# A change to a kernel

A Trainium2 kernel in raw Bass. Each change is traced through the code before it is run; then its result is given, and at the end why.

## The inputs

The reference program's inputs, by name, type and shape:

~~~text
x: float32 [8, 256, 256]
ctx_1024: float32 [8, 256, 256]
mask_BxS2_bf1: bool [8, 256]
L0_attn_w_cq: float32 [256, 96]
L0_attn_g_qnorm: float32 [96]
L0_attn_w_dq_nope: float32 [96, 512]
L0_attn_w_dq_rope: float32 [96, 1024]
L0_attn_w_ckv: float32 [256, 32]
L0_attn_g_kvnorm: float32 [32]
L0_attn_w_dk_nope: float32 [32, 512]
L0_attn_w_dv: float32 [32, 512]
L0_attn_w_krope: float32 [256, 64]
L0_attn_w_imp: float32 [256, 1]
L0_attn_w_selk: float32 [256, 1536]
L0_attn_w_selv: float32 [256, 512]
L0_attn_w_wink: float32 [256, 1536]
L0_attn_w_winv: float32 [256, 512]
L0_attn_w_gate: float32 [256, 3]
L0_attn_w_proj: float32 [512, 256]
L0_xattn_Wq: float32 [256, 256]
L0_xattn_bq: float32 [256]
L0_xattn_Wk: float32 [256, 256]
L0_xattn_bk: float32 [256]
L0_xattn_Wv: float32 [256, 256]
L0_xattn_bv: float32 [256]
L0_xattn_Wo: float32 [256, 256]
L0_xattn_bo: float32 [256]
L0_ffn_W1: float32 [8, 256, 1024]
L0_ffn_b1: float32 [8, 1024]
L0_ffn_W2: float32 [8, 1024, 256]
L0_ffn_b2: float32 [8, 256]
L0_ffn_Wr: float32 [256, 8]
L0_ffn_br: float32 [8]
~~~

## The kernel

This version passes the check below. Parts that the changes do not touch are left out, as marked.

~~~python
from contextlib import ExitStack
import numpy as np
import concourse.bass as bass
from concourse import mybir
F32 = mybir.dt.float32
F32R = mybir.dt.float32r
BF16 = mybir.dt.bfloat16
U8 = mybir.dt.uint8
ALU = mybir.AluOpType
ACT = mybir.ActivationFunctionType
AX = mybir.AxisListType.X
P = 128
NB, T, C = 8, 256, 256
NT = T // P
NC = C // P
NH = 16
HD = 32
QK = 3 * HD
HW = NH * HD
QL, KL = 96, 32
KEEP = 64
RP = 2 * HD
PA = QL + KL + RP + 3
XD = 16
SLOTS = 8
NE, HID = 8, 1024
# ... lines 27 to 33 stand in the diff
NCH = NTOK // CH
LOW, HIGH = -3.0e38, 3.0e38
MASK_FILL = -1.0e8
BREATHERS = (5, 9, 14)
HEAD_START = 2
VECTOR_TURNS = (1, 5, 9, 13, 14, 15)
VALUE_STEPS = ((7, 11, 15, 19), (8, 12, 16, 19))
LATE_TURNS = (1, 3, 5, 7, 9, 11, 13, 14, 15)
LATE_SCORES = (0, 2, 0, 2, 0, 2, 0, 2)
ATT_SCALE = 1.0 / float(np.sqrt(np.float32(QK)))
X_SCALE = 1.0 / float(np.sqrt(np.float32(XD)))
# ... lines 45 to 51 stand in the diff
PT_SLOTS = 8
PR_SLOTS = 4
QUAD = 4
CUT = 9
PRIMED = 1
def prime(eng, sems):
    for s in sems:
        eng.sem_inc(s, PRIMED)
class Signal:
    def __init__(self, sem, per, base=0):
        self.sem, self.per, self.base = sem, per, base
    def at(self, i, k):
        return i * self.per + (k + self.base)
class BankPlan:
    def __init__(self, full, free):
        self.full, self.free = full, free
        self.place, self.count, self.ahead = {}, {}, {}
    def add(self, name, bank, ahead=False):
        assert ahead or not self.ahead.get(bank), (name, bank)
        self.place[name] = (bank, self.count.get(bank, 0), ahead)
        self.count[bank] = self.count.get(bank, 0) + 1
        self.ahead[bank] = self.ahead.get(bank, 0) + ahead
    def bank(self, name):
# ... lines 75 to 88 left out
    def __init__(self, sem, per=0, i=0):
        self.sem, self.per, self.i, self.n = sem, per, i, 0
    def step(self):
        self.n += 1
        return self.sem
# ... lines 94 to 99 left out
def interleave(main, side):
    for n, _ in enumerate(main):
# ... lines 102 to 106 left out
def block_plan(full, free):
    plan = BankPlan(full, free)
    for h in range(NH):
        for half in range(2):
            if h >= HEAD_START:
                plan.add(("s", h, half), f"S{2 * (h % 2) + half}")
        for half in range(2):
            plan.add(("pT", h, half), f"T{half}")
# ... lines 115 to 132 left out
    for n, name in enumerate((
            "first", "imp", ("kw", 0, "a"), ("kw", 0, "b"), ("kw", 0, "n"), "gate",
# ... lines 135 to 137 left out
            "pos", ("v1", 0), "xsel", ("v1", 1), ("ks", "ab"), ("ks", "nv"))):
        plan.add(name, FRONT_BANKS[n % len(FRONT_BANKS)], ahead=True)
    for n, name in enumerate((("ksT", 0), ("ksT", 1))):
        plan.add(name, ("X", "T1")[n % 2], ahead=True)
    for h in range(HEAD_START):
        for half in range(2):
            plan.add(("s", h, half), f"S{2 * (h % 2) + half}", ahead=True)
    return plan
EARLY = 3
LINE = 64
def placed(nc, ctx, name, shape, dt=F32):
    gap = -(-(-nc.sbuf_base // 32) * 32) % LINE
    if gap:
        ctx.enter_context(nc.sbuf_tensor(f"{name}_gap", [P, gap // 4], F32))
    return ctx.enter_context(nc.sbuf_tensor(name, shape, dt))
class Shared:
    def __init__(self, nc, ctx):
        base = -(-nc.sbuf_base // 32) * 32
        ctx.enter_context(nc.sbuf_tensor("arena", [P, 30208], F32))
        def put(name, at, shape, dt=F32):
            return nc.alloc_sbuf_tensor_at(name, shape, dt, offset=base + at)
        self.w_qd = put("w_qd", 0, [P, 4, HW])
        self.w_kw = put("w_kw", 8192, [P, NC, 3, HW])
        self.w_ks = put("w_ks", 20480, [P, NC, 3, HW])
        self.w_vw = put("w_vw", 32768, [P, NC, HW])
        self.w_vs = put("w_vs", 36864, [P, NC, HW])
        self.x_hi = put("x_hi", 0, [P, NC, NTOK], F32R)
        self.x_lo = put("x_lo", 16384, [P, NC, NTOK], F32R)
        self.big = put("big", 32768, [P, 2, TILES * NE * NE])
        self.rot = put("rot", 40960, [P, 2, NH, P])
        self.qT = put("qT_sb", 57344, [P, NH, T])
# ... lines 169 to 175 stand in the diff
        self.small = put("small", 90112, [P, 6, TILES * NE])
        self.turned = put("turned", 94208, [NE, NTOK])
        self.b2 = put("b2_sb", 32768, [P, NE, C])
        self.b1 = put("b1_sb", 102400, [P, NE, NHT])
        self.rt = put("route_t", 102656, [P, NE, TILES])
        self.lower8 = put("lower8", 103168, [P, NE, NE])
        self.st = put("st2", 103424, [P, TILES, 6])
        self.mv = put("mv2", 103808, [P, TILES, 2])
        self.ve = put("ve2", 103936, [P, TILES])
        self.rstd = put("rstd2", 104000, [P, TILES])
        self.half = put("half2", 104064, [P, TILES])
        self.x2 = put("x2", 104448, [P, TILES, C])
        def sb(name, shape, dt=F32):
            return placed(nc, ctx, name, shape, dt)
        self.ident = sb("ident", [P, P])
        self.r_raw = sb("r_raw", [P, NC, NE])
        self.r_hi = sb("r_hi", [P, NC, NE], F32R)
        self.r_lo = sb("r_lo", [P, NC, NE], F32R)
        self.b_r = sb("b_r", [P, NE])
class HandOver:
    def __init__(self, banks, rows_done, split_hi, split_lo):
        self.banks, self.rows_done, self.split_hi, self.split_lo = banks, rows_done, split_hi, split_lo
def attention_stage(nc, outer, block, sh, w):
    ctx = ExitStack()
    with ctx:
        def sb(name, shape, dt=F32):
            return placed(nc, ctx, name, shape, dt)
# ... lines 203 to 207 left out
        def ps(name):
            return pst[plan.bank(name)]
# ... lines 210 to 243 left out
        cs_up = sb("cs_up", [P, 2, HD])
        cs_turned = sb("cs_turned", [P, 2, T])
        ident = sh.ident
        upper = sb("upper", [P, P])
        ones = sb("ones", [P, P])
        cmask = sb("cmask", [P, 2 * P])
        tie = sb("tie", [P, NT, T])
        count = sb("count", [P, KEEP])
        halves = sb("halves", [P, 4])
        xin = sb("xin", [P, NT, C])
        cin = sb("cin", [P, NT, C])
        mrow = sb("mrow", [P, T], U8)
        xT = sb("xT_sb", [P, NC, T])
        cT = sb("cT_sb", [P, NC, T])
        x1T = cT
        pa = sb("pa", [P, NT, PA])
        xres = sb("xres", [P, NT, C])
        lat = sb("lat", [P, NT, QL])
        k1r = sb("k1r", [P, NT, P])
        ktmp = sb("ktmp", [P, 4, NT, HD])
        latT = sb("latT_sb", [P, 2, T])
        sq = ktmp[:, :, :, :].rearrange("p k t d -> p (k t d)")[:, 0:QL]
        ss = sb("ss", [P, 4])
        rs = sb("rs", [P, 4])
# ... lines 268 to 278 stand in the diff
        rot, qT, kT, v1, vw, vs = sh.rot, sh.qT, sh.kT, sh.v1, sh.vw, sh.vs
        sm = sb("sm", [P, 2, SW])
        pr = sb("pr", [P, PR_SLOTS, SW])
        pT = sb("pT_sb", [P, PT_SLOTS // 2, 1024])
        pT_rot = rot[:, :, :, :].rearrange("p u h d -> p (u h d)").rearrange("p (k n) -> p k n", n=1024)
        def turned(h):
# ... lines 285 to 290 stand in the diff
        pTx = pT_flat[:, 0:PT_SLOTS * NT * T].rearrange("p (k n) -> p k n", k=PT_SLOTS)
        cmp1 = sb("cmp1", [P, NT, T])
        cmp2 = sb("cmp2", [P, NT, T])
        pieces = rot[:, :, :, :].rearrange("p u h d -> p u (h d)").rearrange("p u (s n) -> p u s n", s=4)
        def split4(row):
            return row.rearrange("p (b t n) -> p b t n", b=2, t=NT)
        def strip_part(k):
            if k < 3:
                at = NT * T + k * (HW // PR_SLOTS)
                return pr[:, :, at:at + HW // PR_SLOTS].rearrange("p (b t) n -> p b t n", b=2)
            return split4(rt3[:, :])
        def rot_part(k, n):
            if k < 3:
                at = NT * T + k * (HW // PR_SLOTS)
                part = pr[0:n, :, at:at + HW // PR_SLOTS]
                return part.rearrange("p a (h d) -> p a h d", d=HD)
            return rt3[0:n, :].rearrange("p (a h d) -> p a h d", a=PR_SLOTS, d=HD)
        nmx = sb("nmx", [P, 2, 6])
        den = sb("den", [P, 2, 6])
        rden = sb("rden", [P, 2, 6])
        oT = sb("oT", [P, 4, T])
        x1 = sb("x1", [P, NT, C])
        st = sb("st", [P, NT, 8])
# ... lines 314 to 322 left out
        s_const = sem("consts_done")
# ... lines 324 to 348 left out
        pv_done = Signal(sem("pv_done"), 2 * NH)
# ... lines 350 to 367 left out
        UNITS = [("kw", 0), ("kw", 1), ("q", 0), ("q", 1), ("ks", 0)]
        def unit_rows(u):
            kind, t = UNITS[u]
            return (rot[0:KEEP, u % 2, :, :], KEEP) if kind == "ks" else (rot[:, u % 2, :, :], P)
        def landed(eng, u, i):
            eng.wait_ge(moved[u].sem, moved[u].at(i + 1, 0))
        def unit_fill(u, c):
            kind, t = UNITS[u]
            return ("ks", "nv" if c == "n" else "ab") if kind == "ks" else (kind, t, c)
        def unit_part(u, c):
            kind, t = UNITS[u]
            return slice(0, P) if kind != "ks" else slice(KEEP, 2 * KEEP) if c == "b" else slice(0, KEEP)
# ... lines 380 to 382 left out
        def _(sp):
            n = 0
            def load(dst, src, signal):
                nonlocal n
                n += 1
                sp.dma_start(dst, src, allow_slow_non_contiguous=True).then_inc(signal, 16)
# ... lines 389 to 392 left out
            load(w_first[:, :, PA - 3:PA], w["gate"].rearrange("(c p) n -> p c n", p=P), w_first_in)
            load(w_imp[:, :, 0:1], w["imp"].rearrange("(c p) n -> p c n", p=P), w_first_in)
            load(stage[:, 0:NH * QL], w["dq_nopeT"].rearrange("n h c -> n (h c)"), w_absorb_in)
            load(stage[:, NH * QL:NH * QL + HW], w["dkT"].rearrange("n h c -> n (h c)"), w_absorb_in)
# ... lines 397 to 401 left out
            load(cs_up[KEEP:2 * KEEP, 0, :], w["cos"][0:KEEP], w_table_in)
            load(cs_up[KEEP:2 * KEEP, 1, :], w["sin"][0:KEEP], w_table_in)
# ... lines 404 to 408 left out
            for dst, name in ((wx_q, "xqT"), (wx_k, "xkT"), (wx_v, "xvT"), (wx_o, "xoT")):
                load(dst[:, :, :], w[name].rearrange("(c p) n -> p c n", p=P), w_late_in)
# ... lines 411 to 419 left out
            def move(i, u, part):
                kind, half = UNITS[u]
                for j in range(STRIPS):
                    dst = slice(HD * part, HD * part + HD)
                    heads_ = slice(4 * j + 2 * half, 4 * j + 2 * half + 2)
                    to = kT[dst, heads_, KEEP:KEEP + T] if kind == "kw" else qT[dst, heads_, :]
# ... lines 426 to 446 left out
                    sp.wait_ge(plan.full_sem("xsel"), plan.after("xsel", i + 1))
                    sp.sem_inc(s_pass, 1)
                    sp.wait_ge(xres_sb.sem, xres_sb.at(i + 1, 1))
                    sp.sem_inc(s_pass, 1)
                    sp.dma_start(xin[:, :, :], x_rows[2:NB][i]).then_inc(x_in.sem, 16)
            load_ctx(0, 0)
            moves(0)
            sp.wait_ge(plan.full_sem("xsel"), plan.after("xsel", 0))
            sp.wait_ge(xres_sb.sem, xres_sb.at(0, 1))
            sp.dma_start(xin[:, :, :], x_rows[1]).then_inc(x_in.sem, 16)
            for i in range(NB - 2):
                turn(i, True)
            turn(NB - 2, False)
            sp.wait_ge(pv_done.sem, pv_done.at(NB - 1, NH))
            sp.dma_start(sh.w_raw[:, 0:2, :], w["W1"].rearrange("e (c p) h -> e p c h", p=P)[0]).then_inc(s_raw0, 16)
            sp.dma_start(sh.w_raw[:, 2:4, :].rearrange("p a (b d) -> p (a b) d", d=C),
                         w["W2"].rearrange("e (t p) d -> e p t d", p=P)[0]).then_inc(s_raw0, 16)
            sp.dma_start(sh.b1[:, :, :], w["b1"]).then_inc(s_raw0, 16)
            sp.wait_ge(s_raw0, 48)
        @block.gpsimd
        def _(pool):
            prime(pool, [rope_out.sem])
            ch = Chain(s_const)
# ... lines 470 to 475 stand in the diff
            pool.affine_select(out=upper[:, :], in_=ones[:, :], compare_op=ALU.is_ge, fill=0.0,
                               base=0, pattern=[[1, P]], channel_multiplier=-1).then_inc(ch.step(), 1)
            pool.memset(cmask[:, :], 0.0).then_inc(ch.step(), 1)
            pool.memset(tie[:, :, :], 1.0).then_inc(ch.step(), 1)
            pool.memset(k1r[:, :, :], 0.0).then_inc(ch.step(), 1)
            pool.iota(count[:, :], pattern=[[1, KEEP]], base=1, channel_multiplier=0,
                      allow_small_or_imprecise_dtypes=True).then_inc(ch.step(), 1)
            pool.wait_ge(ch.sem, ch.value())
            pool.affine_select(out=cmask[:, P:2 * P], in_=cmask[:, P:2 * P], compare_op=ALU.is_ge,
                               fill=LOW, base=0, pattern=[[-1, P]], channel_multiplier=1).then_inc(ch.step(), 1)
            for t in range(NT):
                pool.affine_select(out=tie[:, t, :], in_=tie[:, t, :], compare_op=ALU.is_gt,
                                   fill=0.0, base=P * t, pattern=[[-1, T]], channel_multiplier=1).then_inc(ch.step(), 1)
            assert ch.n == CONSTS
            def front(i):
                for _ in range(3):
                    yield
                pool.wait_ge(sumsq.sem, sumsq.at(i, 1))
                pool.tensor_tensor(rs[:, :], ss[:, :], halves[:, :], ALU.pow).then_inc(rms_sb.sem, 1)
                def rope_sums(u):
                    rows_, n = unit_rows(u)
                    if u >= 2:
                        landed(pool, u - 2, i)
# ... lines 499 to 514 left out
                    for g in range(2):
                        half = slice(2 * g, 2 * g + 2)
                        pool.tensor_tensor(x2_[:, half], r[1][:, half], r[3][:, half], ALU.add
# ... lines 518 to 524 left out
            def normalise(i, h):
                pool.wait_ge(rden_sb.sem, rden_sb.at(i, h + 1))
                for n, (half, off, width, m, q, br) in enumerate(SEG):
                    p_ = pr[:, h % PR_SLOTS, SEG_AT[n]:SEG_AT[n] + width]
                    last = pool.tensor_tensor(p_, p_, rden[:, h % 2, n:n + 1].to_broadcast([P, width]),
# ... lines 530 to 542 left out
            def cross(i, following):
# ... lines 544 to 560 left out
                def split_weights(piece, cols, done):
                    pool.wait_ge(s_split0_hi, piece + 1)
                    ins = pool.tensor_tensor(sh.w_lo0[:, piece, cols], sh.w_raw[:, piece, cols],
                                             sh.w_hi0[:, piece, cols].bitcast(F32), ALU.subtract)
# ... lines 565 to 574 left out
                for k in range(3, CUT):
                    if following is not None:
                        head_step(following, k)
                    elif k in (3, 4):
# ... lines 579 to 597 left out
        def _(act):
# ... lines 599 to 603 left out
            act.wait_ge(s_const, CONSTS)
            def evacuate(i, name, dst, src, scale=None):
                act.wait_ge(plan.full_sem(name), plan.after(name, i))
                if scale is None:
                    ins = act.copy(dst, src)
                else:
                    ins = act.activation(dst, src, ACT.Copy, scale=scale)
                ins.then_inc(plan.free_sem(name), 1)
                return ins
            def front(i):
# ... lines 614 to 626 left out
                def absorbed(t):
                    f = ("q", t, "c")
                    evacuate(i, f, pieces[:, t, 3, :], ps(f)[:, :])
                def values_out(name, t, dst, scale):
                    evacuate(i, (name, t), dst[:, t, :], ps((name, t))[:, :], scale)
                yield
                evacuate(i, "first", pa[:, :, :],
# ... lines 634 to 642 left out
                act.activation(gl[:, 3:6], gl[:, 0:3], ACT.Exp, bias=gl[:, 6:7], scale=1.0 / T,
                               accum_out=gl[:, 7:8]).then_inc(gate_exp.sem, 1)
                yield
                nope(1)
                yield
                act.wait_ge(gate_done.sem, gate_done.at(i, 1))
                values_out("vw", 0, vw, gate[:, 2:3])
                yield
                values_out("vw", 1, vw, gate[:, 2:3])
                yield
                yield
                nope(2)
                absorbed(0)
                yield
                if i:
                    act.wait_ge(plan.free_sem("proj"), plan.after("proj", i - 1))
                act.copy(xres[:, :, :], xin[:, :, :]).then_inc(xres_sb.sem, 1)
                yield
                nope(3)
                absorbed(1)
                yield
                yield
                values_out("v1", 0, v1, gate[:, 0:1])
                yield
                yield
                values_out("v1", 1, v1, gate[:, 0:1])
# ... lines 669 to 675 stand in the diff
                         ps(("ksT", 0))[0:QK, :].rearrange("p (h t) -> p h t", h=8))
            def heads_out(i, name, g):
                act.wait_ge(pv_done.sem, pv_done.at(i, NH + 8 * g + 8 if name == "ox" else 4 * g + 4))
                act.copy(oT[:, g, :], ps((name, g))[:, 0:T]).then_inc(plan.free_sem((name, g)), 1)
            def exps(i, h):
                if h >= PR_SLOTS:
                    act.wait_ge(plan.full_sem(("pT", h - PR_SLOTS, 1)), plan.after(("pT", h - PR_SLOTS, 1), i))
                elif not first_row(i):
                    f = ("pxT", NH + h - PR_SLOTS)
                    act.wait_ge(plan.full_sem(f), plan.after(f, i - 1))
                for n, (half, off, width, m, q, br) in enumerate(SEG):
                    if n in (0, 3):
                        masked = ("s", h, half)
                        act.wait_ge(plan.free_sem(masked), plan.after(masked, i))
                    a = SEG_AT[n]
                    last = act.activation(pr[:, h % PR_SLOTS, a:a + width], sm[:, h % 2, a:a + width], ACT.Exp,
                                          bias=nmx[:, h % 2, n:n + 1], scale=-1.0,
                                          accum_out=den[:, h % 2, n:n + 1])
                last.then_inc(exp_done.sem, 1)
            def turn_probs(i, h):
                f = ("pT", h, 1)
                if h >= PT_SLOTS:
# ... lines 698 to 704 stand in the diff
                if k < NH:
                    exps(i, k)
                if k >= 4 and (k - 4) % 4 == 3:
                    heads_out(i, "o", (k - 4) // 4)
            def heads(i):
                for k in range(CUT, NH + 4):
                    head_step(i, k)
                    if k >= NH - 1:
                        yield
            def cross(i, following):
                act.wait_ge(ctx_turned.sem, ctx_turned.at(i, 1))
                act.copy(cT[:, :, :], ps("ctxT")[:, :].rearrange("p (c t) -> p c t", c=NC)
                         ).then_inc(plan.free_sem("ctxT"), 1)
                yield
                yield
                evacuate(i, "x1T", x1T[:, :, :], ps("x1T")[:, :].rearrange("p (c t) -> p c t", c=NC))
                yield
                act.wait_ge(qx_done.sem, qx_done.at(i, 1))
                for b in range(NC):
                    for a in range(2):
                        ins = act.activation(qx[:, a, b, :], ps("qx")[:, T * b:T * b + T], ACT.Identity,
                                             bias=bq2[:, a, b:b + 1], scale=parity[:, a:a + 1])
                        ins.then_inc(qx_sb.sem, 1)
# ... lines 728 to 730 left out
                def exps_x(h):
# ... lines 732 to 736 left out
                    for q in range(NT):
                        last = act.activation(prx[:, h % PR_SLOTS, T * q:T * q + T], smx[:, h % 2, T * q:T * q + T],
                                              ACT.Exp, bias=nmx[:, h % 2, q:q + 1], scale=-1.0,
                                              accum_out=den[:, h % 2, q:q + 1])
                    last.then_inc(exp_done.sem, 1)
                def turn_probs_x(h):
                    if on_vector(i, h):
                        return
                    if h >= PT_SLOTS:
                        act.wait_ge(pv_done.sem, pv_done.at(i, NH + h - PT_SLOTS + 1))
# ... lines 747 to 764 left out
            def split_high(piece):
                act.copy(sh.w_hi0[:, piece, :], sh.w_raw[:, piece, :]).then_inc(s_split0_hi, 1)
# ... lines 767 to 775 left out
            def expert_front():
# ... lines 777 to 780 left out
                def scores_out(j):
                    f = ("route", j)
                    act.wait_ge(late.full_sem(f), late.after(f, 0))
                    act.copy(sh.turned[:, CH * j:CH * j + CH], pst[late.bank(f)][0:NE, :]
# ... lines 785 to 808 left out
        def _(dve):
            dve.memset(pst["T1"][:, :], 0.0).then_inc(s_wide, 1)
            dve.wait_ge(s_const, CONSTS)
            dve.tensor_reduce(group8[:, :], ident[:, :].rearrange("p (g d) -> p g d", d=XD), AX, ALU.add
# ... lines 813 to 827 left out
            def front(i):
                c = Chain(s_front, FRONT_STEPS, i)
                def rope_products(u, k):
# ... lines 831 to 840 left out
                    for m in range(2):
                        w_ = m if k == 0 else 1 - m
                        if u < 4:
                            table = cs_turned[:, w_, :].rearrange("p (t n) -> p t n", t=NT).unsqueeze(1).to_broadcast(
                                [P, 2, NT, P])
                            dst = strip_part(2 * k + m)
                        else:
                            table = cs_up[KEEP:2 * KEEP, w_:w_ + 1, :] if k == 1 else cs[0:n, w_, t:t + 1, :]
                            table = table.unsqueeze(1).to_broadcast([n, PR_SLOTS, NH // PR_SLOTS, HD])
                            dst = rot_part(2 * k + m, n)
                        if k == 0:
                            dve.wait_ge(rope_out.sem, rope_out.at(i, 2 * u - 1 + m if u else 0))
                        ins = dve.tensor_tensor(dst, src, table, ALU.mult)
# ... lines 854 to 857 left out
                        elif m == 1 and u < 4:
# ... lines 859 to 862 left out
                def own_scores():
                    dve.wait_ge(plan.free_sem("imp"), plan.after("imp", i))
                    for t in range(NT):
                        dve.tensor_tensor_reduce(out=cmp1[:, t, 0:P], in0=srow[:, P * t:P * t + P], in1=ident[:, :],
                                                 scale=1.0, scalar=0.0, op0=ALU.mult, op1=ALU.add,
                                                 accum_out=scol[:, t:t + 1]).then_inc(c.step(), 1)
                    dve.wait_ge(c.sem, c.value())
                def beaten_by(t):
                    dve.tensor_scalar(cmp1[:, t, :], srow[:, :], scol[:, t:t + 1], 0.0, ALU.is_gt, ALU.add,
                                      accum_out=above[:, t:t + 1]).then_inc(c.step(), 1)
                    dve.scalar_tensor_tensor(cmp2[:, t, :], srow[:, :], scol[:, t:t + 1], tie[:, t, :],
                                             ALU.is_equal, ALU.mult, accum_out=level[:, t:t + 1]).then_inc(c.step(), 1)
# ... lines 875 to 882 left out
                for t in range(NT):
                    dve.tensor_tensor_reduce(out=sq[:, 0:QL], in0=pa[:, t, 0:QL], in1=pa[:, t, 0:QL],
                                             scale=1.0, scalar=0.0, op0=ALU.mult, op1=ALU.add,
                                             accum_out=ss[:, t:t + 1]).then_inc(c.step(), 1)
                    dve.wait_ge(c.sem, c.value())
                    dve.tensor_tensor_reduce(out=sq[:, 0:KL], in0=pa[:, t, QL:QL + KL],
                                             in1=pa[:, t, QL:QL + KL],
                                             scale=1.0, scalar=0.0, op0=ALU.mult, op1=ALU.add,
# ... lines 891 to 902 left out
                dve.wait_ge(plan.full_sem("gate"), plan.after("gate", i))
                dve.tensor_copy(gl[:, 0:3], ps("gate")[:, 0:3]).then_inc(plan.free_sem("gate"), 1)
                dve.wait_ge(plan.free_sem("gate"), plan.after("gate", i))
# ... lines 906 to 911 left out
                for n, (v, f) in enumerate(((xa, cos), (xa, sin), (xb, sin), (xb, cos))):
# ... lines 913 to 931 left out
                dve.tensor_scalar(gate[:, 0:3], gl[:, 3:6], gl[:, 6:7], None, ALU.mult
# ... lines 933 to 946 left out
                dve.tensor_tensor(rank[:, :], above[:, :], level[:, :], ALU.add).then_inc(c.step(), 1)
                dve.wait_ge(c.sem, c.value())
                dve.tensor_scalar(sel[:, :], rank[:, :], float(KEEP), None, ALU.is_lt).then_inc(sel_sb.sem, 1)
# ... lines 950 to 954 left out
                dve.wait_ge(plan.full_sem("pos"), plan.after("pos", i))
                dve.tensor_copy(pos[:, :], ps("pos")[:, 0:NT]).then_inc(plan.free_sem("pos"), 1)
                dve.wait_ge(plan.free_sem("pos"), plan.after("pos", i))
                for t in range(NT):
                    dve.tensor_scalar(pick[:, t, :], count[:, :], pos[:, t:t + 1], sel[:, t:t + 1],
# ... lines 960 to 965 left out
                dve.tensor_copy(xselT[:, :, :],
                                ps("xsel")[:, 0:NC * KEEP].rearrange("p (c k) -> p c k", c=NC)
# ... lines 968 to 976 left out
                dve.tensor_copy(kT[:, 8:16, 0:KEEP],
# ... lines 978 to 985 left out
            def scores(i, h):
                if h >= 2 or not first_row(i):
                    dve.wait_ge(exp_done.sem, exp_done.at(i, h - 1))
                for n, (half, off, width, m, q, br) in enumerate(SEG):
                    f = ("s", h, half)
# ... lines 991 to 993 left out
                    a = SEG_AT[n]
                    ins = dve.tensor_tensor_reduce(
                        out=sm[:, h % 2, a:a + width], in0=ps(f)[:, off:off + width],
                        in1=cmask[:, m:m + width], scale=-ATT_SCALE, scalar=HIGH, op0=ALU.add, op1=ALU.min,
# ... lines 998 to 1000 left out
            def turn_probs(i, h):
                f = ("pT", h, 0)
                dve.wait_ge(plan.full_sem(f), plan.after(f, i))
                if h >= PT_SLOTS:
                    dve.wait_ge(pv_done.sem, pv_done.at(i, h - PT_SLOTS + 1))
                elif h == PT_SLOTS // 2 and not first_row(i):
                    dve.wait_ge(pv_done.sem, pv_done.at(i, 0))
                dve.tensor_copy(turned(h)[:, 0:512], ps(f)[:, :]).then_inc(plan.free_sem(f), 1)
# ... lines 1009 to 1042 left out
            def normalise(i, k, done):
                dve.wait_ge(rstd_sb.sem, rstd_sb.at(i, k))
                for t in range(NT):
                    dst = x1[:, t, :] if k == 1 else sh.x2[:, NT * i + t, :]
                    last = dve.tensor_scalar(dst, x1[:, t, :], mv[:, t, 0:1], rstd[:, t:t + 1],
                                             ALU.subtract, ALU.mult)
                last.then_inc(done.sem, 1)
            def cross(i, following):
# ... lines 1051 to 1078 left out
                def scores_x(h):
# ... lines 1080 to 1083 left out
                    for q in range(NT):
                        ins = dve.tensor_tensor_reduce(
                            out=smx[:, h % 2, T * q:T * q + T], in0=pst[turns.bank(f)][:, T * q:T * q + T],
                            in1=fill, scale=-X_SCALE, scalar=HIGH, op0=ALU.add, op1=ALU.min,
                            accum_out=nmx[:, h % 2, q:q + 1])
                    ins.then_inc(turns.free_sem(f), 1)
                def turn_probs_x(h):
# ... lines 1091 to 1094 left out
                    if h >= PT_SLOTS:
                        dve.wait_ge(pv_done.sem, pv_done.at(i, NH + h - PT_SLOTS + 1))
                    dve.tensor_copy(pTx[:, h % PT_SLOTS, :], pst[turns.bank(f)][:, :]).then_inc(turns.free_sem(f), 1)
                for h in range(NH + 4):
# ... lines 1099 to 1108 left out
                    elif following is not None and h == NH + 2:
# ... lines 1110 to 1112 left out
                    elif following is not None and h >= NH:
# ... lines 1114 to 1158 left out
        def _(pe):
            for banks in (plan, late):
                prime(pe, [*banks.full.values(), *banks.free.values()])
            def mm(out, lhsT, rhs, start=True, stop=True):
                return pe.matmul(out, lhsT, rhs, start=start, stop=stop)
            def absorb():
                pe.wait_ge(w_absorb_in, 16 * N_ABSORB)
                for n, h in enumerate(STRIP_HEADS):
                    last = mm(pst["S0"][0:QL, HD * n:HD * n + HD], stage[:, QL * h:QL * h + QL],
# ... lines 1168 to 1170 left out
            pe.wait_ge(s_const, CONSTS)
# ... lines 1172 to 1178 left out
            def product(i, name, m, n, lhs, rhs):
                pe.wait_ge(plan.free_sem(name), plan.before(name, i))
                ks = len(lhs)
                for k in range(ks):
                    last = mm(ps(name)[0:m, 0:n], lhs[k], rhs[k], k == 0, k == ks - 1)
# ... lines 1184 to 1186 left out
            def turn_x(i):
# ... lines 1188 to 1190 left out
                for c in range(NC):
                    for t in range(NT):
                        last = pe.transpose(pst["O"][:, T * c + P * t:T * c + P * t + P], xin[:, t, P * c:P * c + P],
                                            ident[:, :])
                last.then_inc(x_turned.sem, 1)
            def front(i):
                def turn_selected():
                    rows_, n = unit_rows(4)
                    pe.wait_ge(sel_nope.sem, sel_nope.at(i, 1))
                    for g in range(2):
# ... lines 1201 to 1204 left out
                        for k in range(8):
                            last = pe.transpose(ps(f)[0:QK, n * k:n * k + n], rows_[:, 8 * g + k, 0:QK],
                                                ident[0:n, 0:n])
                        last.then_inc(plan.full_sem(f), 1)
                def turned_product(name, weights, moving):
                    pe.wait_ge(plan.free_sem(name), plan.before(name, i))
                    for b in range(2):
                        block_ = slice(P * (2 * name[1] + b), P * (2 * name[1] + b) + P)
                        for c, (w_, x_) in enumerate(zip(weights, moving)):
                            last = mm(ps(name)[:, T * b:T * b + T], w_[:, block_], x_, c == 0, c == len(weights) - 1)
# ... lines 1215 to 1218 left out
                def window_values(t):
                    product(i, ("vw", t), P, HW, tok(xT, t), [w_vw[:, c, :] for c in range(NC)])
                def queries(t, s):
                    turned_product(("q", t, "nabc"[s]), [w_q[:, s, :]], [latT[0:QL, 0, :]])
                def selected(name, lower, upper_):
                    pe.wait_ge(plan.free_sem(name), plan.before(name, i))
                    for c in range(NC):
                        for k, w_ in enumerate((lower, upper_)):
                            last = mm(ps(name)[KEEP * k:KEEP * k + KEEP, 0:HW], xselT[:, c, :], w_[c],
# ... lines 1228 to 1231 left out
                def latent_values(t):
                    product(i, ("v1", t), P, HW, [latT[QK:P, 1, P * t:P * t + P]], [w_dv[QK:P, :]])
# ... lines 1234 to 1237 left out
                for t in range(NT):
                    for c in range(NC):
                        last = mm(ps("first")[:, T * t:T * t + PA], xT[:, c, P * t:P * t + P], w_first[:, c, :],
# ... lines 1241 to 1255 left out
                product(i, "gate", P, 3, [ones[:, :]] * NT, [pa[:, t, PA - 3:PA] for t in range(NT)])
# ... lines 1257 to 1265 left out
                for t in range(NT):
                    pe.transpose(ps("latT")[0:QL, P * t:P * t + P], lat[:, t, :], ident[:, :])
                for t in range(NT):
                    last = pe.transpose(ps("latT")[:, T + P * t:T + P * t + P], k1r[:, t, :], ident[:, :])
# ... lines 1270 to 1289 left out
                pe.wait_ge(plan.free_sem("pos"), plan.before("pos", i))
                mm(ps("pos")[:, 0:1], upper[:, :], sel[:, 0:1])
                mm(ps("pos")[:, 1:2], ones[:, :], sel[:, 0:1], True, False)
                mm(ps("pos")[:, 1:2], upper[:, :], sel[:, 1:2], False, True).then_inc(plan.full_sem("pos"), 1)
# ... lines 1294 to 1298 left out
                for c in range(NC):
                    for t in range(NT):
                        last = mm(ps("xsel")[:, KEEP * c:KEEP * c + KEEP], xin[:, t, P * c:P * c + P],
# ... lines 1302 to 1309 left out
                selected(("ks", "ab"), [w_ks[:, c, 1, :] for c in range(NC)], [w_ks[:, c, 2, :] for c in range(NC)])
                yield
                selected(("ks", "nv"), [w_ks[:, c, 0, :] for c in range(NC)], [w_vs[:, c, :] for c in range(NC)])
                yield
                yield
                turn_selected()
            def scores(i, h):
                q0, q1 = (qT[:, h, P * q:P * q + P] for q in range(NT))
                A, B = ps(("s", h, 0)), ps(("s", h, 1))
                pe.wait_ge(plan.free_sem(("s", h, 0)), plan.before(("s", h, 0), i))
                mm(A[:, 0:P], q0, latT[:, 1, 0:P])
                mm(A[:, P:P + KEEP + T], q1[0:QK], kT[:, h, :]).then_inc(plan.full_sem(("s", h, 0)), 1)
                pe.wait_ge(plan.free_sem(("s", h, 1)), plan.before(("s", h, 1), i))
                mm(B[:, 0:KEEP + P], q0[0:QK], kT[:, h, 0:KEEP + P])
                mm(B[:, KEEP + P:KEEP + P + T], q1, latT[:, 1, :]).then_inc(plan.full_sem(("s", h, 1)), 1)
            def head_scores(i, h):
                if h == 0:
                    landed(pe, 0, i)
                    landed(pe, 2, i)
                    pe.wait_ge(plan.free_sem(("ksT", 1)), plan.after(("ksT", 1), i))
                    pe.wait_ge(plan.free_sem(("ksT", 0)), plan.after(("ksT", 0), i))
                if h == 2:
                    landed(pe, 1, i)
                    landed(pe, 3, i)
                scores(i, h)
            def head_step(i, k):
                def turn_probs(h):
# ... lines 1337 to 1349 stand in the diff
                    g = h0 // 4
                    if h0 % 4 == 0:
                        pe.wait_ge(plan.free_sem(("o", g)), plan.before(("o", g), i))
                    pe.wait_ge(plan.free_sem(("pT", h0 + QUAD - 1, 0)), plan.after(("pT", h0 + QUAD - 1, 0), i))
# ... lines 1354 to 1360 stand in the diff
                            col = slice(HD * h, HD * h + HD)
                            q = turned(h)
                            if piece == 0:
                                mm(o, v1[:, 0, col], q[:, 0:T], True, False)
                            elif piece == 1:
                                mm(o[:, P:T], v1[:, 1, col], q[:, T:T + P], False, False)
                            elif piece == 2:
# ... lines 1368 to 1375 stand in the diff
                    turn_probs(k - 3)
                if k >= 4 and (k - 4) % QUAD == QUAD - 1:
                    values(k - 4 - (QUAD - 1))
            def heads(i, following):
                for k in range(CUT, NH + 4):
                    head_step(i, k)
                    if k == NH - 1 and following is not None:
                        turn_x(following)
                    if k >= NH:
                        yield
            def project(i, name, wo):
                pe.wait_ge(plan.free_sem(name), plan.before(name, i))
                groups = 4 if name == "proj" else 2
                last_heads = ("o" if name == "proj" else "ox", groups - 1)
                pe.wait_ge(plan.free_sem(last_heads), plan.after(last_heads, i))
                for t in range(NT):
                    for g in range(groups):
                        last = mm(ps(name)[:, T * t:T * t + C], oT[:, g, P * t:P * t + P], wo[:, g, :],
                                  g == 0, g == groups - 1)
                last.then_inc(projx_done.sem if name == "projx" else plan.full_sem(name), 1)
            def cross(i, following):
                project(i, "proj", w_proj)
                pe.wait_ge(c_in.sem, c_in.at(i, 32))
                last = transpose4(i, "ctxT", [(ps("ctxT")[:, T * c + P * t:T * c + P * t + P],
                                               cin[:, t, P * c:P * c + P])
                                    for c in range(NC) for t in range(NT)], ident[:, :])
                last.then_inc(ctx_turned.sem, 1)
                yield
                def linear(name, src, wt):
                    pe.wait_ge(plan.free_sem(name), plan.before(name, i))
                    for t in range(NT):
                        for c in range(NC):
                            last = mm(ps(name)[:, T * t:T * t + C], src[:, c, P * t:P * t + P], wt[:, c, :],
                                      c == 0, c == NC - 1)
                    last.then_inc(plan.full_sem(name), 1)
                def turned_linear(name, src, wt):
                    pe.wait_ge(plan.free_sem(name), plan.before(name, i))
                    for b in range(NC):
                        for c in range(NC):
                            last = mm(ps(name)[:, T * b:T * b + T], wt[:, c, P * b:P * b + P], src[:, c, :],
# ... lines 1416 to 1422 left out
                transpose4(i, "x1T", [(ps("x1T")[:, T * c + P * t:T * c + P * t + P], x1[:, t, P * c:P * c + P])
                                   for c in range(NC) for t in range(NT)], ident[:, :])
# ... lines 1425 to 1431 left out
                def scores_x(h0):
# ... lines 1433 to 1437 left out
                    for q in range(NT):
                        for h in (h0, h0 + 1):
                            strip = slice(HD * (h % 4), HD * (h % 4) + HD)
                            turns, f, row_ = sx(i, h)
                            last = mm(pst[turns.bank(f)][:, T * q:T * q + T], qx[strip, a, b, P * q:P * q + P],
# ... lines 1443 to 1445 left out
                def turn_probs_x(h):
# ... lines 1447 to 1449 left out
                    for k in range(NT):
                        for q in range(NT):
                            last = pe.transpose(pst[turns.bank(f)][:, T * k + P * q:T * k + P * q + P],
                                                prx[:, h % PR_SLOTS, T * q + P * k:T * q + P * k + P], ident[:, :])
                    last.then_inc(turns.full_sem(f), 1)
                def values_x(h0):
# ... lines 1456 to 1462 left out
                    for k in range(NT):
                        for h in heads_:
                            j = h % 4
                            at = XD + HD * h - XD * a
                            last = mm(ps(("ox", g))[HD * j:HD * j + HD, 0:T], vx[:, k, at:at + HD],
                                      pTx[:, h % PT_SLOTS, T * k:T * k + T], a == 0 and k == 0,
                                      a == 1 and k == NT - 1)
                            if k == NT - 1:
                                last.then_inc(pv_done.sem, 1)
# ... lines 1472 to 1499 left out
            def expert_front():
                def rows_turned(j, c):
                    f = ("x2T", j, c)
                    pe.wait_ge(late.free_sem(f), late.before(f, 0))
                    for k in range(CH // P):
                        last = pe.transpose(pst[late.bank(f)][:, P * k:P * k + P],
                                            sh.x2[:, CH // P * j + k, P * c:P * c + P], ident[:, :])
                    last.then_inc(late.full_sem(f), 1)
                def route_scores(j):
# ... lines 1509 to 1517 left out
                    for n, (a, b) in enumerate(terms):
                        last = mm(pst[late.bank(f)][0:NE, :], a, b, n == 0, n == len(terms) - 1)
# ... lines 1520 to 1547 left out
    last = NB - 1
# ... lines 1549 to 1552 left out
def expert_stage(nc, outer, block, sh, ends, w, out):
    ctx = outer
    if True:
        def sb(name, shape, dt=F32):
            return placed(nc, ctx, name, shape, dt)
# ... lines 1558 to 1576 left out
        x2, x_hi, x_lo, w_raw, ident = sh.x2, sh.x_hi, sh.x_lo, sh.w_raw, sh.ident
        small, scT, b1, b2 = sh.small, sh.turned, sh.b1, sh.b2
# ... lines 1579 to 1584 left out
        lower8, rt, half, st, mv, ve, rstd = sh.lower8, sh.rt, sh.half, sh.st, sh.mv, sh.ve, sh.rstd
# ... lines 1586 to 1635 left out
        def _(pool):
            c = Chain(s_const)
            pool.memset(lower8[:, :, :], 1.0).then_inc(c.step(), 1)
            pool.memset(half[:, :], -0.5).then_inc(c.step(), 1)
# ... lines 1640 to 1642 left out
            def rstds(j):
                tiles = slice(TT * j, TT * j + TT)
                pool.wait_ge(s_var, j + 1)
                pool.tensor_tensor(rstd[:, tiles], ve[:, tiles], half[:, tiles], ALU.pow).then_inc(s_rstd, 1)
# ... lines 1647 to 1663 left out
            for tt in range(TT):
                t = TT * (NCH - 1) + tt
                pool.wait_ge(s_var, NCH + tt)
                pool.tensor_tensor(rstd[:, t:t + 1], ve[:, t:t + 1], half[:, t:t + 1], ALU.pow).then_inc(s_rstd, 1)
# ... lines 1668 to 1831 left out
        def _(pe):
            def mm(out_, lhsT, rhs, start=True, stop=True):
                return pe.matmul(out_, lhsT, rhs, start=start, stop=stop)
# ... lines 1835 to 1837 left out
            def router():
# ... lines 1839 to 1844 left out
                for n, (a, b) in enumerate(terms):
                    last = mm(pst["Y2"][0:NE, :], a, b, n == 0, n == len(terms) - 1)
                last.then_inc(pre.full_sem("scores"), 1)
            def turned_scores():
                pe.wait_ge(pre.free_sem("scores"), pre.after("scores", 0))
                given_up(pe, "X")
                for t in range(TILES):
                    last = pe.transpose(pst["Y3"][:, NE * t:NE * t + NE], scT[:, P * t:P * t + P],
                                        ident[0:NE, 0:NE])
                last.then_inc(pre.full_sem("route"), 1)
            def last_rows():
                pe.wait_ge(*ends.rows_done)
                for c in range(NC):
# ... lines 1858 to 1860 left out
                    for k in range(TT):
                        last = pe.transpose(pst[pre.bank(f)][:, P * k:P * k + P],
                                            x2[:, TT * LAST_ROWS + k, P * c:P * c + P], ident[:, :])
# ... lines 1864 to 1875 left out
            def turn(i, last_turn):
                def hidden(s):
# ... lines 1878 to 1881 left out
                    elif s == 0:
# ... lines 1883 to 1885 left out
                    for ht in range(NHT):
# ... lines 1887 to 1890 left out
                        col = slice(P * ht, P * ht + P)
                        terms = [x for c in range(NC) for x in split_terms(
                            (w_hi[e][:, c, col], x_hi[:, c, tok]), (w_lo[e][:, c, col], x_lo[:, c, tok]))]
                        for n, (a, b) in enumerate(terms):
                            last = mm(pst[plan.bank(f)][:, :], a, b, n == 0, n == len(terms) - 1)
# ... lines 1896 to 1898 left out
                def outputs(s):
# ... lines 1900 to 1903 left out
                    for tt in range(TT):
# ... lines 1905 to 1915 left out
                        for n, (a, b) in enumerate(terms):
                            last = mm(pst[plan.bank(f)][:, 0:C], a, b, n == 0, n == len(terms) - 1)
# ... lines 1918 to 1930 left out
def _layouts(a):
    def heads(x, parts):
        return x.reshape(x.shape[0], NH, parts, HD).transpose(0, 2, 1, 3).reshape(x.shape[0], parts, HW)
    def strips(x, parts):
        return x.reshape(x.shape[0], NH, parts, HD)[:, STRIP_HEADS].transpose(0, 2, 1, 3).reshape(x.shape[0], parts, HW)
    turned = np.array([XD * (8 * b + 4 * a + j) + d for b in range(NC) for j in range(4) for a in range(2)
# ... lines 1937 to 1940 left out
    at, xa, ff = "L0_attn_w_", "L0_xattn_", "L0_ffn_"
    return {
        "x": g["x"], "ctx": g["ctx_1024"], "mask": g["mask_BxS2_bf1"].view(np.uint8),
        "cq": g[at + "cq"], "ckv": g[at + "ckv"], "krope": g[at + "krope"], "gate": g[at + "gate"],
# ... lines 1945 to 1952 left out
        "xqT": g[xa + "Wq"].T[:, turned], "xkT": g[xa + "Wk"].T[:, turned], "xvT": g[xa + "Wv"].T,
        "xoT": g[xa + "Wo"].T[turned],
        "bqk": np.stack([g[xa + "bq"], g[xa + "bk"]])[:, turned].reshape(2, NC, P).transpose(2, 0, 1),
# ... lines 1956 to 1972 left out
~~~

## The check

Each version is built for the chip and then run in the instruction-level simulator with its race detector on. The run must end, and the outputs must be finite and agree with the reference within bounds. A version can fail by a data race, a semaphore race, a deadlock, NaN or inf, wrong values, a read of memory that it has not written, or a refusal by the build. The simulator fills memory that was never written with NaN and refuses most reads of bytes that still belong to an earlier tile.

## Change 1, to the kernel above

~~~diff
--- before.py
+++ after.py
@@ -27,7 +27,7 @@
 NTOK = NB * T
 TILES = NTOK // P
 NHT = HID // P
-CONSTS = 12
+CONSTS = 14
 FRONT_STEPS = 26
 CROSS_STEPS = 10
 CH = 512
@@ -45,7 +45,7 @@
 LN_EPS, RMS_EPS = 1e-5, 1e-6
 SEG = [(0, 0, 128, 128, 0, 0), (0, 128, 64, 0, 1, 1), (0, 192, 256, 0, 1, 2),
        (1, 0, 64, 0, 0, 1), (1, 64, 128, 128, 0, 2), (1, 192, 256, 0, 1, 0)]
-SEG_AT = [0, 128, 192, 448, 512, 640]
+SEG_AT = [0, 128, 256, 192, 512, 640]
 SW = 896
 STRIP_HEADS = [4 * j + b for b in range(4) for j in range(4)]
 STRIPS = P // HD
@@ -169,7 +169,7 @@
         self.kT = put("kT_sb", 73728, [QK, NH, KEEP + T])
         self.v1 = put("v1_sb", 94208, [P, NT, HW])
         self.vw = put("vw_sb", 98304, [P, NT, HW])
-        self.vs = put("vs_sb", 102400, [KEEP, HW])
+        self.vs = put("vs_sb", 102400, [P, HW])
         self.w_raw = put("w_raw", 40960, [P, 4, 1024])
         self.w_hi0 = put("w_hi0", 57344, [P, 4, 1024], F32R)
         self.w_lo0 = put("w_lo0", 73728, [P, 4, 1024], F32R)
@@ -268,11 +268,8 @@
         gl = sb("gl", [P, 8])
         gate = sb("gate_sb", [P, 4])
         srow = sb("srow", [P, T])
-        scol = sb("scol", [P, NT])
-        rank = sb("rank", [P, NT])
-        above, level = sb("above", [P, NT]), sb("level", [P, NT])
-        sel = sb("sel", [P, NT])
-        pos = sb("pos_sb", [P, NT])
+        marks = sb("marks", [P, 6, NT])
+        scol, rank, above, level, sel, pos = (marks[:, k, :] for k in range(6))
         pick = ktmp[:, :, :, :].rearrange("p k t d -> p (k t d)")[:, 0:NT * KEEP].rearrange(
             "p (t k) -> p t k", t=NT)
         xselT = lat[:, :, :].rearrange("p t n -> p (t n)")[:, 0:NC * KEEP].rearrange("p (c k) -> p c k", c=NC)
@@ -285,6 +282,7 @@
             k = h % PT_SLOTS
             return pT_rot[:, k, :] if k < PT_SLOTS // 2 else pT[:, k - PT_SLOTS // 2, :]
         rt3 = sb("rt3", [P, HW])
+        vs_up = sb("vs_up", [P, HW])
         smx, prx = sm[:, :, 0:NT * T], pr[:, :, 0:NT * T]
         fill = sm[:, 1, NT * T:NT * T + T]
         pT_flat = pT[:, :, :].rearrange("p a b -> p (a b)")
@@ -470,6 +468,8 @@
             pool.memset(ones[:, :], 1.0).then_inc(ch.step(), 1)
             pool.memset(vx[:, :, :], 0.0).then_inc(ch.step(), 1)
             pool.memset(halves[:, :], -0.5).then_inc(ch.step(), 1)
+            pool.memset(vs[:, :], 0.0).then_inc(ch.step(), 1)
+            pool.memset(vs_up[:, :], 0.0).then_inc(ch.step(), 1)
             pool.wait_ge(ch.sem, ch.value())
             pool.affine_select(out=ident[:, :], in_=ones[:, :], compare_op=ALU.is_equal, fill=0.0,
                                base=0, pattern=[[-1, P]], channel_multiplier=1).then_inc(ch.step(), 1)
@@ -669,7 +669,8 @@
                 yield
                 yield
                 nope(4)
-                evacuate(i, ("ks", "nv"), vs[:, :], ps(("ks", "nv"))[KEEP:2 * KEEP, :], gate[KEEP:2 * KEEP, 1:2])
+                act.activation(vs_up[KEEP:P, :], ps(("ks", "nv"))[KEEP:P, :], ACT.Copy, scale=gate[KEEP:P, 1:2])
+                evacuate(i, ("ks", "nv"), vs[0:KEEP, :], ps(("ks", "nv"))[KEEP:P, :], gate[KEEP:P, 1:2])
                 yield
                 yield
                 evacuate(i, ("ksT", 0), kT[:, 0:8, 0:KEEP],
@@ -698,7 +699,7 @@
                     act.wait_ge(pv_done.sem, pv_done.at(i, h - PT_SLOTS + 1))
                 elif h == PT_SLOTS // 2 and not first_row(i):
                     act.wait_ge(pv_done.sem, pv_done.at(i, 0))
-                evacuate(i, f, turned(h)[:, 512:1024], ps(f)[:, :])
+                evacuate(i, f, turned(h)[:, 512:896], ps(f)[:, 0:384])
             def head_step(i, k):
                 if 3 <= k < NH + 3:
                     turn_probs(i, k - 3)
@@ -1337,13 +1338,12 @@
                     p = pr[:, h % PR_SLOTS, :]
                     pe.wait_ge(prob_sb.sem, prob_sb.at(i, h + 1))
                     for half, blocks in enumerate((
-                            ((0, 0), (640, P), (768, 2 * P), (320, 3 * P)),
-                            ((512, 0), (192, P), (448, 2 * P), (128, 3 * P)))):
+                            ((0, 0), (640, P), (768, 2 * P), (384, 3 * P)),
+                            ((512, 0), (256, P), (128, 2 * P)))):
                         f = ("pT", h, half)
                         pe.wait_ge(plan.free_sem(f), plan.before(f, i))
-                        for n, (a, dst) in enumerate(blocks):
-                            width = KEEP if half == 1 and n >= 2 else P
-                            last = pe.transpose(ps(f)[0:width, dst:dst + P], p[:, a:a + width], ident[:, :])
+                        for a, dst in blocks:
+                            last = pe.transpose(ps(f)[:, dst:dst + P], p[:, a:a + P], ident[:, :])
                         last.then_inc(plan.full_sem(f), 1)
                 def values(h0):
                     heads_ = range(h0, h0 + QUAD)
@@ -1354,7 +1354,7 @@
                     pe.wait_ge(plan.free_sem(("pT", h0 + QUAD - 1, 1)), plan.after(("pT", h0 + QUAD - 1, 1), i))
                     if h0 % 4 + QUAD == 4 and plan.bank(("o", g)) == "X":
                         pe.sem_inc(plan.full_sem(("o", g)), 1)
-                    for piece in range(5):
+                    for piece in range(6):
                         for h in heads_:
                             j = h % 4
                             o = ps(("o", g))[HD * j:HD * j + HD, 0:T]
@@ -1368,8 +1368,10 @@
                                 mm(o[:, P:T], vw[:, 1, col], q[:, T + P:2 * T], False, False)
                             elif piece == 3:
                                 mm(o, vw[:, 0, col], q[:, 2 * T:3 * T], False, False)
+                            elif piece == 4:
+                                mm(o[:, 0:P], vs_up[:, col], q[:, 3 * T:3 * T + P], False, False)
                             else:
-                                mm(o, vs[:, col], q[0:KEEP, 3 * T:4 * T], False, True).then_inc(pv_done.sem, 1)
+                                mm(o[:, P:T], vs[:, col], q[:, 3 * T:3 * T + P], False, True).then_inc(pv_done.sem, 1)
                 if k < NH:
                     head_scores(i, k)
                 if 3 <= k < NH + 3:
~~~

### Trace

**Step 1. Hunks in diff order.**
- `CONSTS` goes from 12 to 14. It is the wait value on `s_const` and is used in an assert.
- `SEG_AT` becomes `[0, 128, 256, 192, 512, 640]`, the column map of `sm` and `pr`.
- `vs` grows from 64 to 128 partitions at arena offset 102400.
- Six `[P, NT]` tensors become slices of `marks` `[P, 6, NT]`.
- `vs_up` `[P, HW]` is a new SBUF tensor.
- Pool gets two new memsets.
- ScalarE gets a new activation into `vs_up` ahead of the `("ks","nv")` evacuation.
- The T1 evacuation shrinks to 384 columns.
- PE uses seven full-width transposes, and `values` has six pieces.

**Step 2. Is the constant count right?** The printed increments are: memsets `ones`, `vx`, `halves` (3), new `vs`, `vs_up` (5), `ident` (6), `upper` (7), `cmask` (8), `tie` (9), `k1r` (10), `count` (11), the `cmask` select (12), two `tie` selects (14). `assert ch.n == CONSTS` holds. ScalarE, VectorE and PE all wait for `CONSTS` before the bodies that touch `vs` or `vs_up`.

**Step 3. Do the segments tile the row?** By n: 0→0:128, 1→128:192, 2→256:512, 3→192:256, 4→512:640, 5→640:896. There is no overlap, and all 896 columns are covered. `scores`, `exps` and `normalise` all index through `SEG_AT`. In `exps`, n=3 waits for half 1 before it reads 192:256, and n=2 at 256:512 belongs to half 0, which was waited for at n=0. Columns from 512 up do not move, so `fill`, `strip_part` and `rot_part` meet the same segments.

**Step 4. Transposes, each block by hand.** Half 0: 0 is latent q0; 640 and 768 are latent q1, keys 0 and 1; 384 = 256+128 is window q1, key tile 1, going to 384:512. Half 1: 512 is window q0; 256 is window q1, key tile 0; 128:256 holds selected q1 (128:192) and selected q0 (192:256). After the turn, rows 0:64 are q1's selected probabilities and rows 64:128 are q0's. Three blocks fill PSUM columns 0:384 on all 128 partitions. `last.then_inc` still fires once per half.

**Step 5. Does the shorter evacuation leave a stale read?** ScalarE writes `turned(h)[:, 512:896]`. Piece 1 reads 256:384, piece 2 reads 384:512, piece 3 reads 512:768, and pieces 4 and 5 read 768:896. No printed reader takes 896:1024 of a turned head. `pTx` covers those bytes of `pT`, but `turn_probs_x` fills a complete slot before its matmul. The free semaphore still rises once.

**Step 6. Are the selected products right?** Piece 4 writes q0's columns `o[:, 0:P]` with `vs_up`: rows 0:64 are zero and rows 64:128 hold values, meeting q0's probabilities. Piece 5 writes q1's columns with `vs`: values in rows 0:64, zeros above. The foreign probabilities are finite and meet zeros. Both operands start at partition 0 with K=128, the output is a 32-partition strip, and N=128, so the shapes are legal.

**Step 7. Accumulation flags.** Piece 0 starts over all 256 columns of the head's own quadrant, so both later halves find their bits set and add. Columns 0:P now never see `stop=True`. The Trainium skill's PSUM page says that the last-matmul flag has no observable effect. Whether the simulator keeps its own account of open groups is not printed; piece 5 does close a matmul in the same bank and quadrant. This remains a small doubt.

**Step 8. `pv_done`.** It rises once per head, on piece 5, and all four piece 4 matmuls precede the first increment. PE matmuls complete in program order by the skill's TensorE page, so a `pv_done` wait also covers reads of `vs_up`.

**Step 9. Does the new activation read PSUM before PE has filled it?** It stands before `evacuate(i, ("ks","nv"), ...)`, and the wait on that fill is inside `evacuate`. The line in front is `nope(4)`. `unit_fill(4, "n")` returns `("ks","nv")`, and `turn_selected` waits for `sel_nope` before it reads unit 4's rows. So `nope(4)` has to read this same bank, and a correct version needs its full wait there. The body of `nope` is left out; the printed names point to coverage. Both new-value reads precede the evacuation's free increment on the same strict FIFO, so PE's refill is held behind them.

**Step 10. Writes against the previous row's PE reads.** The old `vs` write had the same hazard at this place. The only wait now between the two writes is the full wait of `("ks","nv")`, which step 9 places already in `nope(4)`. `heads_out` for g=3 waits for `pv_done` 16 of the row, which covers pieces 4 and 5. For publication, PE waits on `free_sem(("ksT", 0))` in `head_scores`; that evacuation follows both writes on ScalarE.

**Step 11. Operands of the activation.** Output, PSUM input and scale all occupy partitions 64:128 and fp32. The second write keeps the old partition shift, 64:128 to 0:64. `gate` was already consumed by `values_out` after the `gate_done` wait.

**Step 12. Do the zero rows of `vs` survive?** The bytes are 102400 to 104448. `vw` ends at 98304+4096 = 102400 and `x2` begins at 104448, so neither overlaps. `b1`, `rt`, `lower8`, `st2` through `half2` do overlap. `b1` is loaded after `pv_done.at(NB - 1, NH)`. The others are expert-stage state whose bytes also overlapped live rows 0:64 before; piece 5 retires with the same signal. Uses of the left-out kind, such as where `stage` lives, cannot be read.

**Step 13. `marks`.** Each slice is two fp32 per partition at 8-byte distance, disjoint from the others and element-aligned. Slicing a view again is like `q1[0:QK]` on a slice of `qT`. Each name has the same writer and readers as before, so no new overlap in bytes arises.

**Step 14. Space.** `vs_up` adds 2048 bytes per partition. Six 64-byte-spaced tensors shrink to one, giving back about 320. `vs` grows only in partitions inside the fixed arena. Net growth is near 1.7 KiB; too many allocations are left out to form the total.

**Step 15. Weighing.** Layout, products, counts and reuse all agree. Remaining doubts are the space total, the unseen wait in `nope`, and the missing stop flag. The riskiest new access is the ScalarE read of `ps(("ks","nv"))[KEEP:P, :]` before its own wait, closed by `nope(4)` through the mapping in `unit_fill`. The forecast is a pass.

Verdict before the run: it passes the check (chance of passing: 80 in 100).

### Result

The version passed the check. It also gave the right result on a Trainium2 chip.

## Why change 1 passed

A near version failed with a data race:

~~~text
RaceCondition: Serialization hazard (Pool instruction with Q7 core 4 writing SBUF partitions 64-79 then Pool instruction with Q7 core 0 writing SBUF partitions 64-79): the earlier instruction is Pool instruction #7 and engine Pool is only synchronized with Pool instructions through #4 when the current instruction issues; two Q7 cores both reading, or both writing, the same 16 SBUF partitions at the same time can corrupt data and hang the Pool engine (seen on trn2 hardware). Make the Pool engine wait for the earlier instruction's completion before it issues the current one.
Earlier instruction:
[cut]
~~~

From that version to this one:

~~~diff
--- before.py
+++ after.py
@@ -469,6 +469,6 @@
             pool.memset(vx[:, :, :], 0.0).then_inc(ch.step(), 1)
             pool.memset(halves[:, :], -0.5).then_inc(ch.step(), 1)
-            pool.memset(vs[KEEP:P, :], 0.0).then_inc(ch.step(), 1)
-            pool.memset(vs_up[0:KEEP, :], 0.0).then_inc(ch.step(), 1)
+            pool.memset(vs[:, :], 0.0).then_inc(ch.step(), 1)
+            pool.memset(vs_up[:, :], 0.0).then_inc(ch.step(), 1)
             pool.wait_ge(ch.sem, ch.value())
             pool.affine_select(out=ident[:, :], in_=ones[:, :], compare_op=ALU.is_equal, fill=0.0,
~~~

The version holds most narrowly at the two added Pool memsets. The deciding rule comes from the message: two Q7 cores that both write the same 16 partitions, with no wait between the instructions, are a hazard. In a Pool compute instruction the cores are counted from the operand's start partition. The skill's GPSIMD page adds that consecutive Pool instructions are no barrier between cores.

`pool.memset(vs[:, :], 0.0)` and `pool.memset(vs_up[:, :], 0.0)` start at partition 0, like `ones`, `vx` and `halves` before them. Core 4 therefore owns partitions 64-79 in all five, and no wait is needed before `pool.wait_ge(ch.sem, ch.value())`.

The near version had `vs[KEEP:P, :]`, which starts at 64, so its core 0 wrote 64-79. An earlier full-height memset wrote them with core 4, which is the message's pair. Likely the current instruction is that `vs` memset and #7 is one of the full-height memsets before it; the message as printed names neither.

The wider memsets also zero the rows that will hold values. That is harmless: ScalarE passes `act.wait_ge(s_const, CONSTS)`, with `CONSTS` at 14, before it writes `vs_up[KEEP:P, :]` and `vs[0:KEEP, :]`. The opposite halves stay zero, so the mixed probability rows of `q[:, 3 * T:3 * T + P]` add nothing foreign.

The trace in hindsight. The forecast was right. Steps 4, 6 and 12 decided it for values: the three turned blocks, the zero halves that cancel the other query tile, and the arena offsets recount correctly. Step 10 holds: between the `vs_up` write and the `vs` write stands only the full wait inside `evacuate`, and against the previous row's reads `heads_out` waits for `pv_done` at 4*3+4 = 16. The trace counted the new memsets in step 2 but never asked which Q7 core writes which partitions, the risk that the near run exposed. Step 9 rested on the left-out body of `nope`, and step 14 formed no total. The pass settles the doubts about space and the missing stop flag, and shows no fault at the unseen wait.

To carry over. When a change adds a Pool instruction on part of the partitions beside others with no wait between them, count the Q7 cores from each operand's start partition and check that no 16 partitions pass from one core to another.
